# A change to a kernel

A Trainium2 kernel in raw Bass. Each change is traced through the code before it is run; then its result is given, and at the end why.

## The inputs

The reference program's inputs, by name, type and shape:

~~~text
x: float32 [6250, 512]
src: int32 [100000]
dst: int32 [100000]
L0_gnn_W1: float32 [512, 256]
L0_gnn_b1: float32 [256]
L0_gnn_W2: float32 [256, 512]
L0_gnn_b2: float32 [512]
L0_mix_kqv_w: float32 [512, 1536]
L0_mix_kqv_b: float32 [1536]
L0_mix_proj_w: float32 [512, 512]
L0_mix_proj_b: float32 [512]
L0_mix_n1_g: float32 [512]
L0_mix_n1_b: float32 [512]
L0_mix_n2_g: float32 [512]
L0_mix_n2_b: float32 [512]
L0_mix_mlp_w1: float32 [512, 512]
L0_mix_mlp_b1: float32 [512]
L0_mix_mlp_w2: float32 [512, 512]
L0_mix_mlp_b2: float32 [512]
L0_mix_w: float32 [256, 512]
L0_ffn_fc1_w: float32 [256, 512]
L0_ffn_fc1_b: float32 [256]
L0_ffn_fc2_w: float32 [256, 256]
L0_ffn_fc2_b: float32 [256]
~~~

## The kernel

This version passes the check below. Parts that the changes do not touch are left out, as marked.

~~~python
from contextlib import ExitStack
import numpy as np
import concourse.bass as bass
# ... lines 4 to 10 stand in the diff
HID, M, HL = 256, 256, 256
KC, KH = D // 128, HID // 128
RW = HID + 1
EDGE_ROWS, EDGE_COLS = P, E // P
COLS = 1024
PAIRS = E // 256 + NT
UNITS = PAIRS - STEPS
BP = 4
BATCHES = PAIRS // BP
RING = 3 * BP
DST_BITS, SRC_BITS = 13, 13
# ... lines 22 to 24 left out
UW = D + 3 * M
U_AT, F_AT, V_AT, RAW_WORDS = 0, UW, UW + KC * M, UW + KC * M + KC * D
GRAMS = ((0, 0, 128, 0, -0.5), (0, 128, 512, 128, -1.0), (1, 0, 128, 512, -0.5), (1, 128, 256, 640, -1.0),
# ... lines 28 to 36 stand in the diff
    return min(COLS, -(-EDGE_COLS // chunk) * chunk)
def turned(i):
    level, bit = SORT[i]
# ... lines 40 to 48 stand in the diff
        for count in stages:
            assert not any(turned(i) for i in range(at + 1, at + count))
            chunks.append((at, at + count))
            at += count
# ... lines 53 to 58 stand in the diff
BEFORE_SECOND = [sum(TURN) + sum(SECOND[:u]) for u in range(STEPS + 1)]
BEFORE_MLP = BEFORE_SECOND[STEPS] + BETWEEN
BEFORE_LAST = BEFORE_MLP + sum(MLP) + JOIN
# ... lines 62 to 69 left out
def units_before(n):
    return (n + 1) // 2 if n < NT else n - STEPS
# ... lines 72 to 77 left out
class Step:
    def __init__(self, phase, u):
        self.phase, self.u = phase, u
        self.j, self.s = u // 2, u % 2
        self.g = u + STEPS * max(0, phase - 1)
        self.n = self.g
        self.b, self.loads = self.n % 2, self.n // 2
def each_step(phase):
    return [Step(phase, u) for u in range(STEPS)]
def build_program(nc, d):
    ctx = ExitStack()
    with ctx:
        def sb(name, words, dt=F32):
            return ctx.enter_context(nc.sbuf_tensor("sb_" + name, [128, words], dt))
        def new_sem(name):
            return ctx.enter_context(nc.semaphore("s_" + name))
        events, counters = {}, []
        def sem(name):
            counters.append(new_sem(name))
            return counters[-1]
        def ev(name):
            if name not in events:
                events[name] = new_sem("ev_" + name)
            return events[name]
# ... lines 102 to 116 left out
        G_HIGH = sb("gelus_high", G_WORDS)
        sb("mlp1_place", STEP_WORDS + W2_HIGH_AT - G_HIGH_AT - G_WORDS)
        W2_HIGH = sb("mlp2_high", KC * D)
# ... lines 120 to 147 left out
        w2_grams, w2_folds, w2_values = ([f(v[:, at:end]) for v in w2_halves] for f, at, end in (
# ... lines 149 to 178 left out
        (mlp2_w, mlp2_low), (gnn2_w, gnn2_low), (_, gnn2_high) = same_place(KC, D), same_place(KH, D), same_place(KH, D)
        mlp2_high = by_chunk(W2_HIGH[:, :])
        hT_place, z_first = same_place(2 * KC * 2 * P)[0], [same_place(2, D)[0] for _ in range(3)]
        hT3 = hT_place.bitcast(F16).rearrange("p (s h c r) -> p s h c r", s=2, h=2, c=KC)
        accT, acc_low = same_place(KH, 2 * P)[1], same_place(KH, 2 * P)[1]
# ... lines 184 to 190 stand in the diff
        iota_g, past = in_edge(PAIRS), in_edge(PAIRS, dt=F16)
        tile_cols, shift_cols, shared_cols = (in_edge(128, dt=F16) for _ in range(3))
        key_bits = carver(EDGE)(COLS, dt=I32)
# ... lines 194 to 225 left out
        x_in = s1_(2, 2, D)
# ... lines 227 to 239 left out
        qpT, qpT_low = (G_HIGH[:, at:at + KH * 2 * P].rearrange("p (c r) -> p c r", c=KH) for at in (0, KH * 2 * P))
        pmat_high, pmat_low = (W2_HIGH[:, at:at + KH * D].rearrange("p (c n) -> p c n", c=KH) for at in (0, KH * D))
# ... lines 242 to 248 stand in the diff
        mlp1_high = halves_of(EDGE[:, 4 * PAIRS:4 * PAIRS + 3 * D // 2]) + halves_of(mlp1_w[:, 0, :])[1:]
# ... lines 250 to 252 left out
        x3, y3_odd, ll, llT, gT4 = s3_(2, 2, D), s3_(2, D), s3_(HL), s3_(2, P), s3_(2, P)
        Y3_ODD_AT = 4 * D
        s3_(160)
        xn4, dlt, quarter = s3_(D), s3_(HL), s3_(2, HL)
        s3_(256)
        degree_rows = s3_(2, P)
        s3_(256)
        h3, gT3 = s3_(2, D), s3_(KC, 2 * P)
        g_high, g_low = by_chunk(G_HIGH[:, :]), by_chunk(G_LOW[:, :])
# ... lines 262 to 268 stand in the diff
        bank = [ctx.enter_context(nc.psum_tensor(f"bank{i}", [128, 512], F32)) for i in range(6)]
        BA, BB, BC, BD, BE, BF = bank
        turn_bank = ctx.enter_context(nc.psum_tensor("turn_bank", [128, COLS], F32))
        BG, BH = turn_bank[:, 0:512], turn_bank[:, 512:1024]
        def x1_of(t, m):
            return ((BF, BG), (BA, BD))[t.u % 2][m][0:P, :]
# ... lines 275 to 282 left out
        x_d, out_d = rows(d["x"]), rows(d["out"])
        table = nc.dram_tensor("hidden_rows", [N, HID], F32).ap()
        y_d = nc.dram_tensor("y_rows", [N, D], F32).ap()
        z_d = rows(nc.dram_tensor("z_rows", [(P + 1) * NT, D], F32).ap())
        chunks = lambda t: t.rearrange("(c p) n -> p c n", p=128)
        kqv = chunks(d["L0_mix_kqv_w"])
        col = lambda t: t.rearrange("(c p) -> p c", p=128)
        w1_in, w2m_in = new_sem("mlp_w1_in"), new_sem("mlp_w2_in")
        pair = lambda name: [sem(name + "0"), sem(name + "1")]
        e_in, c_in, proj_in, late_in, rows_in = (sem(n) for n in (
            "edges_in", "sort_consts_in", "proj_in", "late_in", "late_rows_in"))
# ... lines 294 to 306 stand in the diff
        (h_rows, tr, h_t, feat, feat_c, r_up, ones_in, kadd, hk_mm, qn, qt, qtc,
         y_mm, y_read, zadd, z_ok, m_mm, hits, g_mm, g_add, x_high) = (sem(n) for n in (
# ... lines 309 to 311 left out
        r_high, r_low = sem("r_high_halves"), sem("r_low_halves")
        hT_high = sem("hT_high_halves")
        qt_low = sem("qT_low")
# ... lines 315 to 322 stand in the diff
        dve_own = [sem(f"dve_own{i}") for i in range(4)]
# ... lines 324 to 334 stand in the diff
                    return done, names.index(name) + 1
        block = ctx.enter_context(nc.Block())
        @block.sync
        def _(sp):
            def load_rows(t):
                sp.dma_start(x_in[0:P, t.b], x_d[:, t.u * 2:t.u * 2 + 2, :]).then_inc(x_ld[t.b], 16)
# ... lines 341 to 379 left out
            def store_y(t):
                sp.wait_ge(y_ok[t.s], t.j + 2)
                sp.dma_start(rows(y_d)[:, t.u * 2:t.u * 2 + 2, :], y_out[0:P, t.s]).then_inc(y_st[t.s], 16)
            def load_yd(u):
                sp.wait_ge(y_st[u % 2], 16 * (u // 2 + 1) + 1)
                sp.dma_start(y3[u % 3][0:P], rows(y_d)[:, 2 * u:2 * u + 2, :]).then_inc(y_ld[u % 3], 16)
            for t in each_step(2):
                if t.u + 2 < STEPS:
# ... lines 388 to 390 left out
                    load_x2(Step(2, t.u + 2))
# ... lines 392 to 397 stand in the diff
                    sp.wait_ge(*made("pmat_product"))
                    sp.dma_start(mlp1_w, chunks(d["L0_mix_mlp_w1"])).then_inc(w1_in, 16)
                elif t.u == 2:
                    sp.dma_start(mb2_bc[:, :], d["L0_mix_mlp_b2"].partition_broadcast(128)).then_inc(rows_in, 16)
                elif t.u == 12:
# ... lines 403 to 409 stand in the diff
                elif t.u == 1:
                    sp.wait_ge(zadd, STEPS - 1)
                    sp.wait_ge(h_rows, STEPS - 1)
                else:
                    sp.wait_ge(a_tr, t.u)
                    sp.wait_ge(deg_tr, t.u)
# ... lines 416 to 422 left out
            def load_z(u):
# ... lines 424 to 426 left out
                sp.dma_start(z4[k][0:P + 1], z_d[:, bass.ds(first_tile(u), 2), :]).then_inc(z_ld[k], 16)
            def store_out(u):
                k = SLOT[u]
                sp.wait_ge(o_ok, u + 2)
# ... lines 431 to 477 stand in the diff
            for t in steps[2:4]:
# ... lines 479 to 488 left out
        def _(pool):
# ... lines 490 to 527 left out
            def low_halves(t):
                pool.wait_ge(r_high, t.u + 2)
                high, low = parted_h[t.b][0:P, :, 0:HID], parted_h[t.b][0:P, :, HID:2 * HID]
# ... lines 531 to 543 left out
            def gathers(end):
                for r in range(issued[0], min(end, UNITS)):
                    if r == 0:
                        pool.wait_ge(k_mm, STEPS * 2 + 1)
                    if r >= RING:
                        pool.wait_ge(g_mm, last_pair(r - RING) + 2)
                    for h in (0, 1):
                        pool.indirect_dma_start(
                            out=ring[:, r % RING * 2 + h, 0:HID], out_offset=None, in_=table,
                            in_offset=bass.IndirectOffsetOnAxis(ap=row_of[:, first_pair(r), h:h + 1], axis=0)
                            ).then_inc(gathered[r % RING], 16)
                issued[0] = max(issued[0], min(end, UNITS))
            def roots(t):
                pool.wait_ge(var_ok, t.u + 2)
                pool.tensor_tensor(rs[0:P, t.s], ve[0:P, t.s], neg_half[0:P, :], ALU.pow).then_inc(rs_ok, 1)
# ... lines 559 to 567 stand in the diff
        @block.tensor
        def _(pe):
# ... lines 570 to 638 left out
            def gram_product(bk, t, m, grams):
                odd = lambda v: v.rearrange("p (b i) -> p b i", i=128)
                outs = (bk[0:P, :], bk[0:P, 128:128 + M], bk[0:P, 256:256 + M], odd(bk[0:P, :])[:, 1::2, :])
                for c in range(KC):
                    at, n = (0, D) if c == 0 else (D + (c - 1) * M, M)
                    first, second = (v[:, at:at + n].bitcast(F32R) if c < 3 else odd(v[:, at:at + n].bitcast(F32R)) for v in grams)
                    high, low = (v[:, t.b, c, m * P:(m + 1) * P].bitcast(F32R) for v in (xh, xl))
# ... lines 646 to 654 left out
            def k_products(t, m):
# ... lines 656 to 665 left out
                product((BB, BF)[m][0:P, :], t, m, lambda h, c: w1_rows[:, h, c, :].bitcast(F32R)).then_inc(w_mm, 1)
# ... lines 667 to 669 left out
            def turn_keys(i):
                pe.wait_ge(sort_ok, sort_ops(i) + 1)
                for b in range(8):
# ... lines 673 to 680 stand in the diff
                    for at, blocks in ((0, within), (1, in_last), (2, in_step)):
# ... lines 682 to 692 left out
                elif u in (SORTED + 3, SORTED + 4):
                    values, needs, done = ((dst_f, "picks", "pe_rows"), (src_f, "rows_read", "pe_lanes"))[u - SORTED - 3]
                    pe.wait_ge(ev(needs), 1)
                    for h, bk in enumerate((BG, BH)):
                        for q in range(4):
                            part = values[:, q * 256 + h * 128:q * 256 + (h + 1) * 128]
# ... lines 699 to 801 left out
            def phase2(t, last):
# ... lines 803 to 844 left out
                for m in (0, 1):
                    for c in range(KH):
                        high, low = (v[:, c, m * P:(m + 1) * P].bitcast(F32R) for v in (qpT, qpT_low))
# ... lines 848 to 857 left out
                elif t.u == 6:
                    mlp1_columns()
            pe.wait_ge(*made("hk"))
            pe.wait_ge(ev("v_split"), 1)
# ... lines 862 to 870 stand in the diff
            pe.wait_ge(*made("q_split"))
            for m in (0, 1):
                q_product(Step(2, 0), m)
                qw_product(Step(2, 0), m)
            groups(TURN[1])
            pe.wait_ge(*made("kptv"))
# ... lines 877 to 886 left out
            def features(t, i):
# ... lines 888 to 890 left out
                for c in (2 * i, 2 * i + 1):
                    out = bk[:, (c % 2) * 250:(c % 2) * 250 + 2 * P]
                    for k in range(KC):
                        high, low = (v[k][:, c * 128:(c + 1) * 128] for v in (mlp1_high, mlp1_low))
# ... lines 895 to 898 left out
            def mlp2(t, i):
                pe.wait_ge(g_split, t.u * 2 + i + 2)
                for m in (0, 1):
                    for k in (2 * i, 2 * i + 1):
                        high, low = (v[:, k, m * P:(m + 1) * P].bitcast(F32R) for v in (g_high, g_low))
# ... lines 904 to 908 left out
            def tail_weights():
                pe.wait_ge(ev_fc, 33)
                pe.wait_ge(feat_c, 2 * TAIL_TURN + 1)
                for i in range(2):
# ... lines 913 to 919 stand in the diff
                elif t.u == 1:
                    pe.wait_ge(feat_c, 2 * STEPS + 1)
                else:
                    pe.wait_ge(dl, t.u - 1)
# ... lines 924 to 929 left out
            def sums_product(bk, m, opened):
                for c in range(KH):
                    high, low = (v[:, c, m * P:(m + 1) * P].bitcast(F32R) for v in (accT, acc_low))
# ... lines 933 to 995 left out
            for a in range(STEPS):
# ... lines 997 to 1013 left out
                if a > 0:
# ... lines 1015 to 1021 stand in the diff
            pe.wait_ge(late_in, 5 * 16 + 1)
# ... lines 1023 to 1059 left out
        def _(act):
# ... lines 1061 to 1111 left out
            def q_kept(u):
# ... lines 1113 to 1115 left out
                elif u == 1:
                    act.wait_ge(*made("q_rest"))
                    kept("q_rest_kept", grams_to(gram_q, (None, None, BG), F32, GRAMS[6:8]))
            def r_rows(t):
                act.wait_ge(r_up, t.u * 2 + 3)
# ... lines 1121 to 1130 stand in the diff
                act.wait_ge(ex, t.g * 2 + 3)
                act.wait_ge(hk_mm, t.u + 1)
                for m in (0, 1):
                    mm = act.activation(kpn[0:P, m], kp[0:P, m], ACT.Copy, scale=s12[0:P, t.u * 2 + m:t.u * 2 + m + 1])
                mm.then_inc(kpn_ok, 1)
                if t.u < STEPS - 1:
# ... lines 1137 to 1142 stand in the diff
                    act.copy(w2_values[0].bitcast(F32R), v_raw).then_inc(ev("v_high"), 1)
            act.wait_ge(ev("rows_listed"), 1)
# ... lines 1145 to 1158 left out
            def hits_until(n):
                while next_hits[0] < BATCHES and BP * (next_hits[0] - 1) <= n:
                    one_hots(next_hits[0])
# ... lines 1162 to 1164 left out
            def roots(first, end, even, odd, done):
                act.wait_ge(y_ok[0], even + 1)
                act.wait_ge(y_ok[1], odd + 1)
                act.activation(tmp_a[0:P, first:end], mv[0:P, first:end, 1], ACT.Sqrt, bias=eps_c[0:P, 1:2]).then_inc(ev(done), 1)
            def norm_rows(t):
# ... lines 1170 to 1173 left out
                for m in (0, 1):
                    last = act.activation(h3[0:P, m], y3[t.u % 3][0:P, m], ACT.Identity,
                                          scale=s1[0:P, t.u * 2 + m:t.u * 2 + m + 1], bias=nm12[0:P, t.u * 2 + m:t.u * 2 + m + 1])
# ... lines 1177 to 1199 left out
            def gelus(t, i):
                act.wait_ge(feat, t.g * 2 + i + 2)
                act.wait_ge(m_mm, max(1, t.u * 2 + i))
                for c in (2 * i, 2 * i + 1):
                    mm = act.activation(gT3[:, c, :], (BA, BB)[i][:, (c % 2) * 250:(c % 2) * 250 + 250], ACT.Gelu,
                                        scale=mlp1_back[:, c:c + 1], bias=m1b[:, c:c + 1])
# ... lines 1206 to 1210 left out
            def copy_llT(t):
                act.wait_ge(ll_tr, t.u + 2)
                act.wait_ge(f1, t.u + 1)
                act.copy(llT.rearrange("p a b -> p (a b)"), BC[:, 0:2 * P]).then_inc(ll_t, 1)
            def copy_degrees(t):
                act.wait_ge(deg_tr, t.u + 2)
                act.copy(degree_rows[0:1].rearrange("p a b -> p (a b)"), BC[0:1, 0:2 * P]).then_inc(deg_ok, 1)
            def tail_gelus(t):
                act.wait_ge(f1, t.u + 2)
                act.wait_ge(f2, t.u + 1)
# ... lines 1221 to 1226 stand in the diff
                for m in (0, 1):
                    mm = act.activation(z[0:P, m], x1_of(t, m), ACT.Identity, scale=up[0:P, t.s, m:m + 1],
                                        bias=nm4[0:P, t.s, m:m + 1])
                mm.then_inc(xu, 1)
# ... lines 1231 to 1234 left out
            for a in range(STEPS):
# ... lines 1236 to 1242 left out
                    copy_hT(steps[a + 1])
                else:
# ... lines 1245 to 1252 stand in the diff
                    act.copy(mlp2_high.bitcast(F32R), mlp2_w).then_inc(made("mlp2_high")[0], 1)
                hits_until(ahead + sum(counts[0:2]))
                if a == 2:
# ... lines 1256 to 1274 stand in the diff
                hits_until(ahead + sum(counts[0:2]))
# ... lines 1276 to 1278 left out
        def _(dve):
            dve.wait_ge(ev("counters_set"), 1)
            n_self = [0]
            def seq(inst):
                n_self[0] += 1
                inst.then_inc(dve_self, 1)
                dve.wait_ge(dve_self, n_self[0] + 1)
            def ts(out, in0, a, op0, b=None, op1=ALU.bypass):
                seq(dve.tensor_scalar(out, in0, a, b, op0, op1))
# ... lines 1288 to 1295 left out
            def edge_keys():
# ... lines 1297 to 1305 left out
                dve.wait_ge(ev("blanks"), 2 * len({columns(i) for i in range(len(SORT))}))
                seq(dve.scalar_tensor_tensor(out=keys[0][0:P, 0:EDGE_COLS].bitcast(I32), in0=src_key[0:P], scalar=DST_BITS,
                                             in1=dst_i[0:P], op0=ALU.logical_shift_left, op1=ALU.bitwise_or))
            sort_n = [0]
# ... lines 1310 to 1317 stand in the diff
                    sort_op(dve.tensor_tensor(half(target, c, lo), a, b, op))
            def last_merge(lo, a_at, b_at, target):
# ... lines 1320 to 1322 left out
            def first_exchange(quarter, a_at, b_at, target):
                for down in (0, 1):
                    a, b = quarter(a_at, down, 0), quarter(b_at, down, 1)
                    plain, minus = (b, a) if down else (a, b)
                    for c, op in ((0, ALU.min), (1, ALU.max)):
                        sort_op(dve.scalar_tensor_tensor(out=quarter(target, down, c), in0=minus, scalar=-1.0, in1=plain,
# ... lines 1329 to 1343 stand in the diff
                    last_merge(lo, a_at, b_at, target)
                elif level == 10:
                    first_exchange(lambda v, down, c: v.rearrange("p (c h e) -> p c h e", c=2, e=2)[:, c, :, down],
                                   a_at, b_at, target)
                else:
                    first_exchange(lambda v, down, c: v.rearrange("p (h e c l) -> p h e c l", e=2, c=2, l=lo)[:, :, down, c],
                                   a_at, b_at, target)
# ... lines 1351 to 1357 stand in the diff
                seq(dve.tensor_tensor(raw, raw, bk[:, 0:n].unsqueeze(1).to_broadcast([128, KC, n]), ALU.subtract))
            def low_parts(t):
                dve.wait_ge(x_high, t.n + 2)
                dve.tensor_tensor(xl[:, t.b].bitcast(F32R), xt[:, t.b], xh[:, t.b], ALU.subtract).then_inc(split, 1)
# ... lines 1362 to 1446 left out
            class Chain:
                def __init__(self, s, per):
                    self.sem, self.per = s, per
                def start(self, t):
                    self.t, self.n = t, 0
                def __call__(self, inst):
                    self.n += 1
                    inst.then_inc(self.sem, 1)
                def wait(self):
                    dve.wait_ge(self.sem, self.t.u * self.per + self.n + 1)
            def next_step(t):
                return Step(t.phase, t.u + 1)
            def kqw_rows(t, m, bk, row, ready):
                dve.wait_ge(w_mm, t.g * 2 + ready + 1)
                dve.wait_ge(ex, t.g * 2 + 1)
                dve.scalar_tensor_tensor(out=kw[0:P, m], in0=bk, scalar=s12[0:P, t.u * 2 + m:t.u * 2 + m + 1],
                                         in1=row[0:P, :], op0=ALU.mult, op1=ALU.add).then_inc(w_ok, 1)
# ... lines 1464 to 1468 left out
                                         accum_out=hsq[0:P, m:m + 1]).then_inc(sq, 1)
# ... lines 1470 to 1478 stand in the diff
                    ts(key_bits, sorted_keys.bitcast(I32), 2 ** DST_BITS - 1, ALU.bitwise_and)
                    ts(dst_f.bitcast(F32R), key_bits, MIDDLE, ALU.subtract)
# ... lines 1481 to 1539 left out
            for t in each_step(1):
# ... lines 1541 to 1546 left out
                for m in (0, 1):
# ... lines 1548 to 1551 left out
                    dve.wait_ge(r_high, t.u + 1)
                    dve.scalar_tensor_tensor(out=rt[0:P, m], in0=(BB, BF)[m][0:P, 0:HID], scalar=s1[0:P, t.u * 2 + m:t.u * 2 + m + 1],
                                             in1=b1_bc[0:P, :], op0=ALU.mult, op1=ALU.add).then_inc(r_up, 1)
                    if last:
# ... lines 1556 to 1570 stand in the diff
                    dve.drain().then_inc(ev("v_split"), 1)
# ... lines 1572 to 1585 left out
            dve.wait_ge(k_mm, STEPS * 2 + 1)
# ... lines 1587 to 1594 stand in the diff
            seq(dve.tensor_tensor(w2_halves[1][:, 0:V_AT].bitcast(F32R), raw_q[:, 0:V_AT], w2_halves[0][:, 0:V_AT], ALU.subtract))
# ... lines 1596 to 1674 left out
            def phase2(t, more, last):
# ... lines 1676 to 1726 left out
                elif t.u == 7:
                    mlp1_halves()
            for t in each_step(2):
# ... lines 1730 to 1736 stand in the diff
                seq(mm)
                seq(dve.tensor_copy(gnn2_high.bitcast(F32R), gnn2_w))
                dve.tensor_tensor(gnn2_low.bitcast(F32R), gnn2_w, gnn2_high, ALU.subtract)
                seq(dve.tensor_scalar(fb2_bc[:, :], fb2_bc[:, :], 0.5, None, ALU.mult))
                dve.drain().then_inc(ev("w2_scaled"), 1)
# ... lines 1742 to 1749 stand in the diff
                own3(dve.tensor_tensor(z, z, mb2_bc[0:P, :].unsqueeze(1).to_broadcast([P, 2, D]),
                                       ALU.add))
            def split_mlp2():
                dve.wait_ge(*made("mlp2_high"))
                dve.tensor_tensor(mlp2_low.bitcast(F32R), mlp2_w, mlp2_high, ALU.subtract).then_inc(made("mlp2_split")[0], 1)
            def split_gelus(t, i):
                part = lambda v: v[:, 2 * i:2 * i + 2, :].rearrange("p a b -> p (a b)")
                dve.wait_ge(feat_c, t.u * 2 + i + 2)
                seq(dve.tensor_copy(part(g_high).bitcast(F32R), part(gT3)))
                dve.tensor_tensor(part(g_low).bitcast(F32R), part(gT3), part(g_high), ALU.subtract).then_inc(g_split, 1)
# ... lines 1760 to 1766 stand in the diff
            def sums_low(t):
                dve.wait_ge(a_t, t.u + 2)
                dve.tensor_tensor(acc_low.rearrange("p a b -> p (a b)").bitcast(F32R), sums_bank(t)[:, 0:500],
                                  accT.rearrange("p a b -> p (a b)"), ALU.subtract).then_inc(a_low, 1)
            def x1_rows(t):
# ... lines 1772 to 1784 left out
                own4.wait()
                dve.tensor_scalar(ve[0:P, t.s], mv4[0:P, t.s, :, 1], EPS1, None, ALU.add).then_inc(var_ok, 1)
            def ll_rows(t):
                z = z_of(t)
                dve.wait_ge(rs_ok, t.u + 2)
# ... lines 1790 to 1798 stand in the diff
                cols = t4[0:P].rearrange("p (c m) -> p c m", m=2)
                dve.wait_ge(ll_tr, t.u + 1)
                dve.scalar_tensor_tensor(out=ll[0:P], in0=cols[:, :, 0], scalar=nms[0:P, t.s:t.s + 1], in1=cols[:, :, 1],
                                         op0=ALU.add, op1=ALU.add).then_inc(llr, 1)
                dve.wait_ge(llr, t.u + 2)
                own4(dve.scalar_tensor_tensor(out=quarter[0:P, t.s], in0=ll[0:P], scalar=-0.25, in1=fb2_bc[0:P, :],
                                              op0=ALU.mult, op1=ALU.add))
                own4.wait()
            def out_rows(t):
# ... lines 1808 to 1812 left out
                dve.wait_ge(xu, t.u + 2)
# ... lines 1814 to 1816 left out
                mm.then_inc(o_ok, 1)
            steps = each_step(0)
            for a in range(STEPS):
# ... lines 1820 to 1826 stand in the diff
                add_groups(counts[0])
# ... lines 1828 to 1880 left out
    low = np.clip(np.floor(at).astype(np.int32), 0, D // 2 - 2)
    w = at - low.astype(np.float32)
    interp = np.zeros((D, D // 2), np.float32)
    interp[np.arange(D), low] = np.float32(1) - w
# ... lines 1885 to 1905 left out
~~~

## The check

Each version is built for the chip and then run in the instruction-level simulator with its race detector on. The run must end, and the outputs must be finite and agree with the reference within bounds. A version can fail by a data race, a semaphore race, a deadlock, NaN or inf, wrong values, a read of memory that it has not written, or a refusal by the build. The simulator fills memory that was never written with NaN and refuses most reads of bytes that still belong to an earlier tile. The race detector takes semaphore waits and drains, with what follows from them, as order. Queue order serves between TensorE's matmuls and transposes, except in the row-tile case below; on another engine it does not order a compute instruction's write after an earlier compute instruction's read, whatever the distance. It also counts as data races, when nothing orders them, two engines on one PSUM bank and 32-partition quadrant, reads included; two matmuls from different row tiles of one tiling mode into one bank and quadrant; and two Pool instructions in which different Q7 cores both read or both write the same 16 partitions, the cores being counted from each operand's start partition. A wait on an engine's compute instruction covers its earlier compute instructions. Most reads of SBUF or PSUM bytes last written under another tensor's name are refused, padding included.

## Change 1, to the kernel above

~~~diff
--- before.py
+++ after.py
@@ -4,7 +4,7 @@
 from concourse import mybir
 F32, F32R, F16, BF16, I32 = (mybir.dt.float32, mybir.dt.float32r, mybir.dt.float16, mybir.dt.bfloat16,
                               mybir.dt.int32)
-ALU, ACT = mybir.AluOpType, mybir.ActivationFunctionType
+ALU, ACT, AXIS = mybir.AluOpType, mybir.ActivationFunctionType, mybir.AxisListType
 N, D, E = 6250, 512, 100000
 P, NT = 125, 50
 STEPS = NT // 2
@@ -28,9 +28,9 @@
          (1, 256, 384, 768, -0.5), (1, 384, 512, 896, -1.0), (2, 0, 128, 1024, -1.0), (2, 128, 256, 1152, -0.5))
 EPS1, EPS2, EPS_ATTN = 1e-5, 1e-3, 1e-8
 assert PAIRS % BP == 0 and EDGE_ROWS * EDGE_COLS == E
-SORT = [(level, bit) for level in range(1, 18) for bit in reversed(range(level))]
+SORT = [(level, bit) for level in range(1, 18) for bit in reversed(range(level)) if level < 17 or bit >= 8]
 def sort_ops(i):
-    return sum((4 if bit == level - 1 and level < 17 else 2) + turned(k) for k, (level, bit) in enumerate(SORT[:i]))
+    return sum(4 if bit == level - 1 and level < 17 else 2 for level, bit in SORT[:i])
 def columns(i):
     level = SORT[i][0]
     chunk = 2 << level
@@ -40,9 +40,9 @@
     return level >= 10 and bit in (level - 1, 6)
 PRESORT = 5
 SORT_DEAL = ((15, 1), (5, 3), (2, 6), (3, 3), (2, 3), (6, 1), (4, 0), (7, 0), (3, 2), (5, 2), (5, 1),
-             (2, 5), (4, 3), (2, 3), (2, 3), (3, 2), (2, 5), (9, 0), (3, 4), (1, 4), (3, 2), (3, 4))
+             (2, 5), (4, 3), (2, 3), (2, 3), (3, 2), (2, 5), (6, 0), (3, 3), (4, 3), (6, 0), (0, 0))
 SORTED = len(SORT_DEAL)
-TURNED_LATE = (6, 11, 12, 13, 15, 16, 17, 19, 20, 21)
+TURNED_LATE = (19,)
 def sort_schedule():
     at, chunks = PRESORT, []
     for stages in SORT_DEAL:
@@ -53,6 +53,17 @@
     assert at == len(SORT) and SORTED == STEPS - 3
     return chunks
 SORT_PARTS = sort_schedule()
+def turned_part(part):
+    if part < len(SORT_PARTS) and SORT_PARTS[part][0] < SORT_PARTS[part][1] and turned(SORT_PARTS[part][0]):
+        return SORT_PARTS[part][0]
+def turns_before(i):
+    return sum(turned(k) for k in range(i))
+def low_span(i):
+    level, bit = SORT[i]
+    across = level >= 10 and bit >= 7
+    return 2 ** bit if not across else 2 ** (bit - 10) if bit >= 10 else 128 * 2 ** (bit - 7)
+def span_half(v, c, lo):
+    return v.rearrange("p (h c l) -> p h c l", c=2, l=lo)[:, :, c]
 def spread(count, parts):
     return [count * (i + 1) // parts - count * i // parts for i in range(parts)]
 TURN, SECOND, BETWEEN, MLP, JOIN, TAIL_TURN = (6, 14, 16), [14, 10, 9, 8] + [7] * (STEPS - 4), 4, [10] + [6] * (STEPS - 1), 6, 2
@@ -184,7 +195,7 @@
         fc1e, fc2_w = (STEP[:, at:at + 2 * HL].rearrange("p (a b) -> p a b", b=HL) for at in (STEP_WORDS - 2 * D, STEP_WORDS - D))
         edge = carver(EDGE)
         keys = [edge(COLS), edge(COLS)]
-        last_bits, last_tile = edge(4, dt=I32), edge(4)
+        last_bits, last_tile, last_keys = edge(4, dt=I32), edge(4), edge(4)
         within, in_last, iota_p = edge(4, NT, dt=F16), edge(4, NT, dt=F16), edge(P)
         in_step, rank_cols = edge(4, NT, dt=F16), edge(8)
         in_edge = carver(EDGE)
@@ -242,7 +253,9 @@
         vb_k = by_chunk(words(kpn))
         n1b_row, n1g_row = words(kw), words(kps)
         unused = [halves[0][:, 0:D], halves[0][:, D:2 * D], words(kp), words(rt)]
-        hk, kptv = x_in[:, 0].rearrange("p a (b c) -> p (a b) c", c=M), x_in[:, 1].rearrange("p a (b c) -> p (a b) c", c=M)
+        kptv = x_in[:, 1].rearrange("p a (b c) -> p (a b) c", c=M)
+        hk_high = [W2_HIGH[:, k * M:(k + 1) * M] for k in range(KC)]
+        hk_low = [G_HIGH[:, k * M:(k + 1) * M] for k in range(3)] + [W2_HIGH[:, KC * M:(KC + 1) * M]]
         mlp1_w = proj_w
         halves_of = lambda v: [v[:, at:at + D // 2].bitcast(F16) for at in range(0, v.shape[1], D // 2)]
         mlp1_squares = [ATT[:, RAW_WORDS + 2 * D:RAW_AT], EDGE[:, 4 * PAIRS:4 * PAIRS + D], halves[0][:, D:2 * D], halves[1][:, D:2 * D]]
@@ -262,7 +275,7 @@
         ve, rs, up, nm4, mv4, nms = s3_(2, 2), s3_(2, 2), s3_(2, 2), s3_(2, 2), s3_(2, 2, 2), s3_(2)
         t4 = s3_(D)
         y3 = [halves[1].rearrange("p (a b) -> p a b", b=D), y3_odd, z_first[1]]
-        z3 = [x3[:, 0], x3[:, 1], z_first[2]]
+        z3 = [x3[:, 0], x3[:, 1], z_first[2], z_first[0]]
         z4 = z_first + [x3[:, 0], x3[:, 1], y3[0], y3[1]]
         z_of = lambda t: z4[SLOT[t.u]]
         interp, fc1_t = (v.rearrange("p a (b c) -> p (a b) c", c=HL) for v in (z4[0], mlp1_w[:, 2:4, :]))
@@ -294,13 +307,14 @@
         gnn_in, r_in, kt_in, w_in, w2_in, v_in, iota_in = (new_sem(n) for n in (
             "r_weights_in", "norm_weights_in", "k_weights_in", "k_rows_in", "q_weights_in", "v_weights_in", "slot_numbers_in"))
         x_ld, x2_ld, xt_ld = (pair(n) for n in ("x_in", "x2_in", "xT_in"))
-        x3_ld, y_ld, z_st = ([sem(f"{n}{k}") for k in range(3)] for n in ("x3_in", "y_in", "z_stored"))
+        y_ld = [sem(f"y_in{k}") for k in range(3)]
+        x3_ld, z_st = ([sem(f"{n}{k}") for k in range(4)] for n in ("x3_in", "z_stored"))
         acc_ld = pair("sums_in")
         r_st, y_st = (pair(n) for n in ("r_stored", "y_stored"))
         z_ld, o_st = ([sem(f"{n}{k}") for k in range(7)] for n in ("z_in", "out_stored"))
         gathered = [new_sem(f"gathered{k}") for k in range(RING)]
         st_sum, st_mean, st_sq, scaled = (sem(n) for n in ("stat_sums", "stat_means", "stat_squares", "row_scales"))
-        sort_ok, sort_tr = sem("sort_exchanges"), sem("keys_transposed")
+        sort_ok, sort_tr, keys_ok = sem("sort_exchanges"), sem("keys_transposed"), sem("lower_keys_copied")
         split, k_mm, w_mm, w_ok, sq, ex, v_mm, kpn_ok = (sem(n) for n in (
             "x_split", "kq_products", "kqw_products", "kqw_rows", "kq_squared", "exps",
             "v_products", "kp_scaled"))
@@ -315,8 +329,8 @@
         g_split = sem("gelus_split")
         a_tr, a_t, a_low, a_mm = sem("acc_transposed"), sem("accT"), sem("accT_low"), sem("w2_products")
         y_ok = pair("y_rows")
-        deg_tr, deg_ok, x1_ok, var_ok, rs_ok, llr, ll_tr, ll_t, f1, gl, f2, dl, xu, o_ok = (sem(n) for n in (
-            "degrees_transposed", "degree_rows", "x1_closed", "x1_variances", "x1_inverse_roots", "ll_rows", "ll_transposed", "llT", "fc1",
+        deg_tr, deg_ok, x1_ok, var_ok, rs_ok, xn_ok, llr, ll_tr, ll_t, f1, gl, f2, dl, xu, o_ok = (sem(n) for n in (
+            "degrees_transposed", "degree_rows", "x1_closed", "x1_variances", "x1_inverse_roots", "x1_halves_scaled", "ll_rows", "ll_transposed", "llT", "fc1",
             "gelu", "fc2", "delta", "x1_scaled", "out_rows"))
         ev_fc = sem("fc_in")
         dve_self, pool_self = sem("dve_self"), sem("pool_self")
@@ -324,11 +338,11 @@
         weights_products, weights_steps, weights_copies = (
             new_sem(n) for n in ("weights_products", "weights_steps", "weights_copies"))
         made_by_pe = ("gnn1_mean", "gnn1_norms", "k_folds", "k_grams", "r_back", "q_folds", "q_grams", "q_rest", "v_means",
-                      "hk_sums", "k_sums", "kptv_product", "pmat_product", "mlp_bias", "mlp1_norms", "mlp1_columns")
+                      "hk_sums", "k_sums", "kptv_product", "pmat_product", "mlp_bias", "mlp1_norms", "mlp1_columns", "fc1_product")
         made_by_dve = ("n1_columns", "gnn1_squares", "k_gained", "r_scales", "q_gained", "r_down", "gnn1_split", "k_split",
                        "q_row", "v_centred", "hk", "q_split", "kptv", "pmat", "mlp1_squares", "mlp1_scales",
                        "mlp1_columns_read", "mlp1_split", "mlp2_split")
-        made_by_act = ("k_folds_high", "k_grams_high", "q_folds_kept", "q_grams_kept", "q_rest_kept", "mlp2_high")
+        made_by_act = ("k_folds_high", "k_grams_high", "q_folds_kept", "q_grams_kept", "q_rest_kept", "mlp2_high", "fc1_halved")
         def made(name):
             for done, names in ((weights_products, made_by_pe), (weights_steps, made_by_dve), (weights_copies, made_by_act)):
                 if name in names:
@@ -392,6 +406,9 @@
                 if t.u == STEPS - 2:
                     sp.wait_ge(*made("mlp1_split"))
                     load_yd(0)
+                    sp.wait_ge(w_mm, 4 * STEPS + 1)
+                    load_yd(2)
+                    sp.dma_start(mlp2_w, chunks(d["L0_mix_mlp_w2"])).then_inc(w2m_in, 16)
                 if t.u < STEPS - 1:
                     store_y(t)
                 if t.u == 1:
@@ -403,7 +420,7 @@
                     sp.wait_ge(*made("mlp1_split"))
                     sp.dma_start(fc1_t, chunks(d["fc1_t"])).then_inc(ev_fc, 16)
             def load_xd(u):
-                sp.dma_start(z3[u % 3][0:P], x_d[:, 2 * u:2 * u + 2, :]).then_inc(x3_ld[u % 3], 16)
+                sp.dma_start(z3[u % 4][0:P], x_d[:, 2 * u:2 * u + 2, :]).then_inc(x3_ld[u % 4], 16)
             def fetch_sums(t):
                 if t.u == 0:
                     sp.wait_ge(tr, 2 * STEPS + 1)
@@ -431,47 +448,49 @@
                 sp.dma_start(out_d[:, bass.ds(first_tile(u), 2), :], z4[k][0:P]).then_inc(o_st[k], 16)
             def store_z(t):
                 sp.wait_ge(z_ok, t.u + 2)
-                sp.dma_start(z_d[1:P + 1, t.u * 2:t.u * 2 + 2, :], z3[t.u % 3][0:P]).then_inc(z_st[t.u % 3], 16)
+                sp.dma_start(z_d[1:P + 1, t.u * 2:t.u * 2 + 2, :], z3[t.u % 4][0:P]).then_inc(z_st[t.u % 4], 16)
             def z_stored(t):
-                sp.wait_ge(z_st[t.u % 3], 16 * (t.u // 3 + 1) + 1)
+                sp.wait_ge(z_st[t.u % 4], 16 * (t.u // 4 + 1) + 1)
             def late_io(a):
                 if a + 3 < STEPS:
                     sp.wait_ge(zadd, a + 2)
                     sp.wait_ge(h_rows, a + 2)
                     load_yd(a + 3)
-                if 2 <= a and a + 1 < STEPS:
-                    z_stored(steps[a - 2])
-                    load_xd(a + 1)
+                if a == TAIL_TURN:
+                    sp.wait_ge(*made("fc1_product"))
+                    load_xd(3)
                 if a == STEPS - 2:
                     fetch_sums(steps[0])
                     fetch_sums(steps[1])
                 if a > 0:
                     store_z(steps[a - 1])
+                if 2 <= a and a + 2 < STEPS:
+                    z_stored(steps[a - 2])
+                    load_xd(a + 2)
                 if a == 2:
                     sp.wait_ge(y_st[0], 16 * 13 + 1)
                     sp.wait_ge(y_st[1], 16 * 12 + 1)
                     for m in (0, 1):
                         sp.dma_start(degree_rows[1:P + 1, m], d["c_ident"][0:P, 0:P]).then_inc(late_in, 16)
                     sp.dma_start(z_d[0], d["L0_gnn_b2"].partition_broadcast(NT)).then_inc(late_in, 16)
+                if a == 4:
+                    sp.dma_start(gnn2_w, chunks(d["L0_gnn_W2"])).then_inc(late_in, 16)
+                    sp.dma_start(fc2_w, chunks(d["fc2_t"])).then_inc(late_in, 16)
             steps = each_step(0)
             sp.wait_ge(v_mm, STEPS + 1)
             load_yd(1)
             load_xd(0)
-            sp.dma_start(mlp2_w, chunks(d["L0_mix_mlp_w2"])).then_inc(w2m_in, 16)
-            load_yd(2)
+            store_y(Step(2, STEPS - 1))
             load_xd(1)
+            sp.wait_ge(w_ok, 4 * STEPS + 1)
+            sp.dma_start(interp, chunks(d["c_interp"])).then_inc(ev_fc, 16)
             load_xd(2)
-            store_y(Step(2, STEPS - 1))
-            sp.dma_start(gnn2_w, chunks(d["L0_gnn_W2"])).then_inc(late_in, 16)
-            sp.wait_ge(w_ok, 4 * STEPS + 1)
-            sp.dma_start(fc2_w, chunks(d["fc2_t"])).then_inc(late_in, 16)
-            sp.dma_start(interp, chunks(d["c_interp"])).then_inc(ev_fc, 16)
             for a in range(STEPS):
                 late_io(a)
             store_z(steps[STEPS - 1])
-            sp.wait_ge(ev("pe_fc1"), 1)
+            sp.wait_ge(*made("fc1_product"))
             sp.wait_ge(late_in, 5 * 16 + 1)
-            for t in steps[-3:]:
+            for t in steps[-4:]:
                 z_stored(t)
             for u in range(5):
                 load_z(u)
@@ -559,9 +578,10 @@
             steps = each_step(0)
             for a in range(STEPS):
                 gathers(units_before(BEFORE_MLP + sum(MLP[:a])) + RING)
-            gathers(units_before(BEFORE_LAST - JOIN) + RING)
+            gathers(units_before(BEFORE_LAST - spread(JOIN, 3)[2]) + RING)
             roots(steps[0])
-            for b in range(STEPS - 1):
+            roots(steps[1])
+            for b in range(1, STEPS - 1):
                 gathers(units_before(BEFORE_LAST + sum(LAST[:b])) + RING)
                 roots(steps[b + 1])
             gathers(UNITS)
@@ -673,8 +693,10 @@
                     mm = pe.transpose(turn_bank[:, b * 128:(b + 1) * 128], keys[i % 2][:, b * 128:(b + 1) * 128], ident[:, :])
                 mm.then_inc(sort_tr, 1)
             def turn_for(part):
-                if part < len(SORT_PARTS) and SORT_PARTS[part][0] < SORT_PARTS[part][1] and turned(SORT_PARTS[part][0]):
-                    turn_keys(SORT_PARTS[part][0])
+                if part == 2 * (SORTED - 1):
+                    turn_keys(len(SORT))
+                elif turned_part(part) is not None:
+                    turn_keys(turned_part(part))
             def sort_part(u):
                 if u == SORTED + 1:
                     pe.wait_ge(ev("within"), 1)
@@ -862,9 +884,10 @@
             for c in range(KC):
                 bk = (BC, BD)[c // 2][:, (c % 2) * M:(c % 2 + 1) * M]
                 for k in range(KC):
-                    for h in (0, 1):
-                        pe.matmul(bk, w2_values[h][:, k, c * 128:(c + 1) * 128], hk[:, k, :],
-                                  start=k == 0 and h == 0, stop=False)
+                    high, low = (w2_values[h][:, k, c * 128:(c + 1) * 128].bitcast(F32R) for h in (0, 1))
+                    pe.matmul(bk, high, hk_high[k].bitcast(F32R), start=k == 0, stop=False)
+                    pe.matmul(bk, high, hk_low[k].bitcast(F32R), start=False, stop=False)
+                    pe.matmul(bk, low, hk_high[k].bitcast(F32R), start=False, stop=False)
                 mm = pe.matmul(bk, bv_bc[0:1, c * 128:(c + 1) * 128], ks_bc[0:1, :], start=False, stop=True)
             mm.then_inc(made("kptv_product")[0], 1)
             groups(TURN[0])
@@ -913,7 +936,7 @@
                     for k in range(i, i + 3):
                         mm = pe.matmul(BB[:, i * HL:(i + 1) * HL], interp[:, k, i * 128:(i + 1) * 128], fc1_t[:, k, :],
                                        start=k == i, stop=k == i + 2)
-                mm.then_inc(ev("pe_fc1"), 1)
+                mm.then_inc(made("fc1_product")[0], 1)
             def acc_transposes(t):
                 if t.u == 0:
                     pe.wait_ge(h_t, 2 * STEPS + 1)
@@ -1015,7 +1038,7 @@
                     mlp2(steps[a - 1], 1)
                 groups(counts[2])
                 if a == TAIL_TURN:
-                    pe.wait_ge(ev("a_fc1"), 1)
+                    pe.wait_ge(*made("fc1_halved"))
                 features(steps[a], 1)
                 groups(counts[3])
             joint = spread(JOIN, 3)
@@ -1121,10 +1144,16 @@
                 act.activation(acc[0:P, t.u * 2:t.u * 2 + 2, 0:HID], rt[0:P], ACT.Relu)
                 act.wait_ge(r_st[t.b], 16 * (t.u // 2) + 1)
                 act.activation(parted_h[t.b][0:P, :, 0:HID], rt[0:P], ACT.Relu).then_inc(r_high, 1)
+            def lower_keys(part):
+                i = turned_part(part)
+                if i is not None:
+                    act.wait_ge(sort_tr, turns_before(i) + 2)
+                    act.copy(span_half(keys[i % 2], 0, low_span(i)), span_half(turn_bank[:, :], 0, low_span(i))).then_inc(keys_ok, 1)
             for t in each_step(1):
                 if t.u + 1 < STEPS:
                     high_parts(next_step(t), w_mm, t.u * 2)
                 act.wait_ge(scaled, t.u + 2)
+                lower_keys(2 * t.u)
                 if t.u == STEPS - 1:
                     r_rows(t)
                 exps(t, lambda t: act.wait_ge(kadd, t.u + 1))
@@ -1137,6 +1166,7 @@
                     r_rows(t)
                 if 0 < t.u < STEPS - 1:
                     stats(next_step(t))
+                lower_keys(2 * t.u + 1)
                 q_kept(t.u)
                 if t.u == STEPS - 3:
                     act.wait_ge(*made("v_centred"))
@@ -1221,6 +1251,10 @@
                 for h in (0, 1):
                     mm = act.activation(gT4[:, h, :], fc1_out[:, h * P:(h + 1) * P], ACT.Gelu, bias=f1b[:, h:h + 1])
                 mm.then_inc(gl, 1)
+            def scaled_half(t):
+                act.wait_ge(rs_ok, t.u + 2)
+                act.wait_ge(llr, t.u + 1)
+                act.activation(xn4[0:P], x1_of(t, 1), ACT.Copy, scale=rs[0:P, t.s, 1:2]).then_inc(xn_ok, 1)
             def scaled_rows(t):
                 act.wait_ge(llr, t.u + 2)
                 z = z_of(t)
@@ -1245,8 +1279,8 @@
                     copy_accT(steps[0])
                 gelus(steps[a], 0)
                 if a == TAIL_TURN:
-                    act.wait_ge(ev("pe_fc1"), 1)
-                    act.activation(fc1e.rearrange("p a b -> p (a b)"), BB[:, :], ACT.Copy, scale=0.5).then_inc(ev("a_fc1"), 1)
+                    act.wait_ge(*made("fc1_product"))
+                    act.activation(fc1e.rearrange("p a b -> p (a b)"), BB[:, :], ACT.Copy, scale=0.5).then_inc(made("fc1_halved")[0], 1)
                 if a == 0:
                     act.wait_ge(w2m_in, 16)
                     act.wait_ge(y_read, 2 * STEPS + 1)
@@ -1256,19 +1290,22 @@
                     roots(EARLY, NT, 13, 12, "other_roots")
             gelus(steps[STEPS - 1], 1)
             copy_accT(steps[1])
-            hits_until(BEFORE_LAST - JOIN)
+            hits_until(BEFORE_LAST - JOIN + spread(JOIN, 3)[0])
             for u in range(3):
                 copy_degrees(steps[u])
-                if u == 1:
-                    hits_until(BEFORE_LAST)
+                if u < 2:
+                    hits_until(BEFORE_LAST - (spread(JOIN, 3)[2], 0)[u])
             for b in range(STEPS):
                 ahead, counts = BEFORE_LAST + sum(LAST[:b]), spread(LAST[b], 4)
                 if b == 0:
                     copy_accT(steps[2])
+                    scaled_half(steps[0])
                     scaled_rows(steps[0])
                 copy_llT(steps[b])
                 if 0 < b and b + 2 < STEPS:
                     copy_accT(steps[b + 2])
+                if b + 1 < STEPS:
+                    scaled_half(steps[b + 1])
                 tail_gelus(steps[b])
                 if b + 3 < STEPS:
                     copy_degrees(steps[b + 3])
@@ -1310,8 +1347,7 @@
             def sort_op(inst):
                 sort_n[0] += 1
                 inst.then_inc(sort_ok, 1)
-            def half(v, c, lo):
-                return v.rearrange("p (h c l) -> p h c l", c=2, l=lo)[:, :, c]
+            half = span_half
             def exchange(lo, a_at, b_at, target):
                 a, b = half(a_at, 0, lo), half(b_at, 1, lo)
                 for c, op in ((0, ALU.min), (1, ALU.max)):
@@ -1329,15 +1365,13 @@
                                                          op0=ALU.mult, op1=op))
             def sort_stage(i):
                 level, bit = SORT[i]
-                across = level >= 10 and bit >= 7
-                lo = 2 ** bit if not across else 2 ** (bit - 10) if bit >= 10 else 128 * 2 ** (bit - 7)
+                lo = low_span(i)
                 dve.wait_ge(sort_ok, sort_n[0] + 1)
                 a_at, b_at, target = (keys[k % 2][:, 0:columns(i)] for k in (i, i, i + 1))
                 if turned(i):
-                    dve.wait_ge(sort_tr, (level - 10) * 2 + (bit == 6) + 2)
+                    dve.wait_ge(sort_tr, turns_before(i) + 2)
+                    dve.wait_ge(keys_ok, turns_before(i) + 2)
                     b_at = turn_bank[:, :]
-                    sort_op(dve.tensor_copy(half(a_at, 0, lo), half(b_at, 0, lo)))
-                    dve.wait_ge(sort_ok, sort_n[0] + 1)
                 if bit < level - 1:
                     exchange(lo, a_at, b_at, target)
                 elif level == 17:
@@ -1351,7 +1385,7 @@
             def sort_stages(first, last):
                 for i in range(first, last):
                     sort_stage(i)
-            sorted_keys = keys[len(SORT) % 2]
+            sorted_keys = turn_bank[:, :]
             def level_start(level):
                 return level * (level - 1) // 2
             def centre(raw, bk, n):
@@ -1470,9 +1504,9 @@
             own1 = Chain(dve_own[0], 1)
             def rank_part(u):
                 if u == SORTED:
-                    dve.wait_ge(sort_ok, sort_n[0] + 1)
-                    last_keys = sorted_keys.bitcast(I32).rearrange("p (q c) -> p q c", c=256)[:, :, 255]
-                    ts(last_bits, last_keys, SRC_BITS + 7, ALU.logical_shift_right)
+                    dve.wait_ge(sort_tr, turns_before(len(SORT)) + 2)
+                    seq(dve.tensor_reduce(last_keys, sorted_keys.rearrange("p (q c) -> p q c", c=256), AXIS.X, ALU.max))
+                    ts(last_bits, last_keys.bitcast(I32), SRC_BITS + 7, ALU.logical_shift_right)
                     ts(last_tile, last_bits, float(KEY_BASE), ALU.subtract)
                     ts(key_bits, sorted_keys.bitcast(I32), DST_BITS, ALU.logical_shift_right, 2 ** SRC_BITS - 1, ALU.bitwise_and)
                     ts(src_f.bitcast(F32R), key_bits, MIDDLE, ALU.subtract)
@@ -1556,15 +1590,15 @@
                         rank_part(SORTED + 4)
                         square_sums(t, m, (BA, BE)[m], x_in[:, t.b])
                 sort_part(2 * t.u)
-                if t.u == SORTED:
-                    rank_part(SORTED + 1)
+                if t.u in (SORTED - 1, SORTED):
+                    rank_part(t.u + 1)
                 dve.wait_ge(ex, t.g * 2 + 3)
                 dve.wait_ge(kadd, t.u + 1)
                 dve.tensor_tensor(kps[0:P], kps[0:P], kp[0:P], ALU.add).then_inc(kadd, 1)
                 sort_part(2 * t.u + 1)
                 q_and_v(t.u)
-                if SORTED <= t.u + 1 < STEPS:
-                    rank_part((SORTED, SORTED + 2, SORTED + 3)[t.u + 1 - SORTED])
+                if SORTED <= t.u < STEPS - 1:
+                    rank_part((SORTED + 2, SORTED + 3)[t.u - SORTED])
                 if t.u == STEPS - 2:
                     dve.wait_ge(ev("v_high"), 1)
                     seq(dve.tensor_tensor(w2_values[1].bitcast(F32R), v_raw, w2_values[0], ALU.subtract))
@@ -1587,8 +1621,11 @@
             dve.memset(ring_h[:, :, ONE], 1.0).then_inc(ones_in, 1)
             dve.wait_ge(*made("k_sums"))
             dve.wait_ge(*made("hk_sums"))
+            dve.wait_ge(r_high, STEPS + 1)
             for i, bk in ((0, BC), (1, BD)):
-                dve.tensor_copy(hk[:, 2 * i:2 * i + 2, :].rearrange("p a b -> p (a b)"), bk[:, :])
+                seq(dve.tensor_copy(W2_HIGH[:, i * D:(i + 1) * D].bitcast(F32R), bk[:, :]))
+                for k in (2 * i, 2 * i + 1):
+                    dve.tensor_tensor(hk_low[k].bitcast(F32R), bk[:, (k % 2) * M:(k % 2 + 1) * M], hk_high[k], ALU.subtract)
             dve.tensor_copy(ks_bc[:, :], BF[:, 0:M])
             dve.drain().then_inc(made("hk")[0], 1)
             dve.wait_ge(ev("q_high"), 1)
@@ -1730,7 +1767,7 @@
                 phase2(t, t.u < STEPS - 2, t.u == STEPS - 1)
             own3, own4 = Chain(dve_own[2], 1), Chain(dve_own[3], 8)
             def late_weights():
-                dve.wait_ge(late_in, 2 * 16 + 1)
+                dve.wait_ge(late_in, 5 * 16 + 1)
                 dve.wait_ge(rows_in, 6 * 16 + 1)
                 for c in range(KH):
                     mm = dve.tensor_scalar(gnn2_w[:, c, :], gnn2_w[:, c, :], r_down[:, c:c + 1], None, ALU.mult)
@@ -1742,8 +1779,8 @@
             dve.wait_ge(rows_in, 6 * 16 + 1)
             def skip_rows(t):
                 own3.start(t)
-                z = z3[t.u % 3][0:P]
-                dve.wait_ge(x3_ld[t.u % 3], t.u // 3 * 16 + 17)
+                z = z3[t.u % 4][0:P]
+                dve.wait_ge(x3_ld[t.u % 4], t.u // 4 * 16 + 17)
                 dve.wait_ge(y_ld[t.u % 3], t.u // 3 * 16 + 17)
                 dve.tensor_tensor(z, z, y3[t.u % 3][0:P], ALU.add).then_inc(zadd, 1)
                 dve.wait_ge(zadd, t.u + 2)
@@ -1760,7 +1797,7 @@
             def z_rows(t):
                 own3.wait()
                 dve.wait_ge(m_mm, 2 * t.u + 3)
-                z = z3[t.u % 3][0:P]
+                z = z3[t.u % 4][0:P]
                 for m, bk in ((0, BC), (1, BD)):
                     mm = dve.tensor_tensor(z[:, m], z[:, m], bk[0:P, :], ALU.add)
                 mm.then_inc(z_ok, 1)
@@ -1790,9 +1827,9 @@
                 own4(dve.scalar_tensor_tensor(out=nm4[0:P, t.s], in0=mv4[0:P, t.s, :, 0], scalar=-1.0, in1=rs[0:P, t.s],
                                               op0=ALU.mult, op1=ALU.mult))
                 dve.tensor_scalar(up[0:P, t.s], rs[0:P, t.s], 1.0, None, ALU.add)
-                own4(dve.tensor_scalar(xn4[0:P], x1_of(t, 1), rs[0:P, t.s, 1:2], None, ALU.mult))
                 own4.wait()
                 dve.tensor_scalar(nms[0:P, t.s:t.s + 1], nm4[0:P, t.s, 0:1], nm4[0:P, t.s, 1:2], 2.0, ALU.add, ALU.mult)
+                dve.wait_ge(xn_ok, t.u + 2)
                 own4(dve.scalar_tensor_tensor(out=t4[0:P], in0=x1_of(t, 0), scalar=rs[0:P, t.s, 0:1],
                                               in1=xn4[0:P], op0=ALU.mult, op1=ALU.add))
                 own4.wait()
@@ -1820,7 +1857,7 @@
                 counts = spread(MLP[a], 4)
                 if a == 4:
                     scales(EARLY, NT, "other_roots", "other_scales")
-                elif a == 3:
+                elif a == 7:
                     late_weights()
                 if a > 0:
                     split_gelus(steps[a - 1], 1)
~~~

### Trace

1. The diff, in its order.
 - `AXIS` is imported. SORT drops level 17, bits 7 to 0. `sort_ops` no longer counts turned copies.
 - `SORT_DEAL` and `TURNED_LATE` change. `turned_part`, `turns_before`, `low_span` and `span_half` are new.
 - `last_keys` joins the edge area. `hk` becomes `hk_high` and `hk_low`, in W2_HIGH and G_HIGH.
 - `z3` has a fourth slot, `z_first[0]`, with four semaphores each for `x3_ld` and `z_st`. `keys_ok` and `xn_ok` are new; `fc1_product` and `fc1_halved` replace two events.
 - SP moves `mlp2_w`, `load_yd(2)`, `gnn2_w`, `fc2_w` and the `load_xd` calls.
 - Pool calls `roots(steps[1])` early.
 - PE turns the final keys and multiplies split `hk` values.
 - ACT gains `lower_keys` and `scaled_half`; some hit batches move.
 - DVE drops its key copy, reads `turn_bank` as sorted keys, splits hk, waits five late loads at a == 7, and drops the `xn4` scaling with its `own4` call.

2. Is the sort schedule consistent? SORT had 153 entries and loses 8, giving 145. The deal rows sum to 16+8+8+6+5+7+4+7+5+7+6+7+7+5+5+5+7+6+6+7+6+0 = 140, and PRESORT adds 5, so `at == len(SORT)` holds. Its 22 rows give SORTED = 22 = STEPS - 3. Turned stages are 45, 48, 55, 59, 66, 71, 78, 84, 91, 98, 105, 113, 120, 129, 136. The part boundaries run 43, 45, 48, 54, 55, 59, 59, 66, 66, 69, 71, 76, 78, 83, 84, 86, 91, 95, 98, 100, 103, 105, 108, 111, 113, 115, 120, 126, 126, 129, 132, 136, 139, 145. Each turned stage starts a nonempty part, so the assertion holds.

3. Does the final turn read the right buffer? Stage 144 targets `keys[(i + 1) % 2]` = keys[1]. `turn_keys(len(SORT))` reads `keys[145 % 2]` = keys[1]. There are 15 earlier turns, so DVE waits for `turns_before(145) + 2` = 17. That is the sixteenth increment over a start of 1. Stopping at bit 8 leaves each group of 256 unordered inside, and `tensor_reduce(... ALU.max)` over c=256 takes the largest key instead of column 255. The two agree.

4. Can `lower_keys` race? For i=45, ACT waits `sort_tr` at 2. The PE turn first waits `sort_ops(45) + 1`, so stage 44's writes to keys[1] are done, and the transposes that read keys[1] are complete. ACT writes the lower halves; DVE waits `keys_ok` 2 before its exchange. ACT and DVE therefore do not read the turn bank together at a turned stage. The last awaited turned stage, 136, has `turns_before` 14 and waits 16 on both. The counts close.

5. hk split. The high copy passes through `seq`, which waits for completion before `hk_low[k]` reads `hk_high[k]`. For i=0 the highs are W2_HIGH words 0 to 511; for i=1, 512 to 1023. The fourth low occupies 1024 to 1279, within KC*D = 2048. Three lows occupy 768 words of G_HIGH. The drain before `made("hk")` covers all subtractions. The added `r_high` wait is for a value that 25 ACT increments over the initial 1 meet.

6. Four-slot z3. Loads 0, 1, 2 come before the loop. Load 3 goes to `z_first[0]`, which held interp, after `fc1_product`. At a=2, SP waits `z_st[0]` at 17 and loads x into slot 0 for u=4, so the DVE wait for u=4 is 1*16+17 = 33, the second transfer. At a=22 it loads u=24 into slot 0 after z_stored(20), which waits 16*6+1 = 97, six stores. Could the later `load_z(0)` overwrite slot 3? `for t in steps[-4:]` waits on all four slots' stores first. This closes.

7. Late weights. At a=2 SP issues three `late_in` increments and at a=4 two more, reaching 1+80 = 81. DVE waits 5*16+1 = 81 at a == 7. SP's a=4 needs earlier DVE steps only, so there is no cycle in the printed lines.

8. `scaled_half`. ACT waits `rs_ok` at u+2 and `llr` at u+1, reads `x1_of(t, 1)` and writes xn4. DVE waits `xn_ok` at u+2 before t4 reads xn4. The previous t4 read of xn4 precedes the `llr` increment, which is issued after an `own4.wait()` covering t4. Bank use differs between m=0 and m=1. The data order is good.

9. The removed `own4`. The class increments its semaphore once per call and waits with `self.t.u * self.per + self.n + 1`. `own3, own4 = Chain(dve_own[2], 1), Chain(dve_own[3], 8)` is untouched context. Is the count per step still 8? Before, the calls printed in `ll_rows` were nm4, xn4, t4 and quarter, four in all. Now they are nm4, t4 and quarter, three. The rest lies in `x1_rows`, and perhaps `out_rows`, whose middles are left out, but no hunk alters a call there.

10. Could the earlier count have been other than 8? With fewer than 8, step u=1 would wait for increments that never come, and the passing version would hang. With 9, by u=24 the waits would be 24 short of the needed value. The nm4 write, then the nms read of it behind `own4.wait()`, would be unordered. The Trainium skill's VectorE page, "The DRAIN you can't avoid", says that same-engine order does not make a read after a write safe, and the check counts it. So the passing count was 8 per step, and it is now 7.

11. Run by hand, with the semaphore starting at 1. Step 0 has base 0: each wait asks n+1 after n increments, and passes. After step 0 the semaphore is 8. In step 1, after n calls, it holds 8+n, while `own4.wait()` asks 1*8 + n + 1 = 9+n. It is one short. DVE stands at that wait, and the next increment is behind it in DVE's own queue. Only DVE calls feed `dve_own[3]`, so no other engine can supply it. Could a reordered step, with x1_rows(1) issued before ll_rows(0), save it? The total issued before any step-1 wait would be no greater, so the shortfall remains.

12. Effects of that stop: `var_ok` follows an `own4.wait()` in `x1_rows`, so Pool's `roots(steps[1])` waits for ever, then ACT's `scaled_half(steps[1])` on `rs_ok`, then PE and the SP stores.

13. Weighing. The sort, hk, z3 and xn4 orders close by their printed waits. The left-out lines could hide a bank conflict in the earlier `lower_keys` or key-turn timing, but nothing printed shows one. The certain fault is the own4 chain: 7 increments against a stride of 8, first met in the tail at step 1. The forecast is a hang.

Verdict before the run: it deadlocks (chance of passing: 4 in 100).

### Result

The version deadlocked.

~~~text
DeadlockException: Deadlock detected!
simulate(): machine quiescent with 10 timeline(s) still parked — deadlock:
  Core 0: DVE waits for an instruction of its own.
  Core 0: DVE is stuck at I-25571 (TensorScalarPtr, kernel.py:1818): s_dve_own3 (Sem231) is 10 and must be >= 11. DVE I-25571 (TensorScalarPtr, kernel.py:1818) would add 1, but DVE is stuck at it; 165 more instructions would add to it.
  Core 0: SP is stuck at I-860 (TensorLoad, kernel.py:439): s_out_rows (Sem224) is 1 and must be >= 2. DVE I-25611 (TensorTensor, kernel.py:1853) would add 1, but comes 19 instructions after I-25571, where DVE is stuck; 24 more instructions would add to it.
  Core 0: ACT is stuck at I-18366 (EventSemaphore, just before kernel.py:1257): s_x1_inverse_roots (Sem214) is 2 and must be >= 3. PL I-4773 (TensorTensor, kernel.py:577) would add 1, but PL is stuck at it; 23 more instructions would add to it.
  Core 0: PL is stuck at I-4773 (TensorTensor, kernel.py:577): s_x1_variances (Sem213) is 2 and must be >= 3. DVE I-25575 (TensorScalarPtr, kernel.py:1823) would add 1, but comes 3 instructions after I-25571, where DVE is stuck; 23 more instructions would add to it.
  Core 0: PE is s
~~~

## Trying a fix

Step 11 found this: `s_dve_own3` is `dve_own[3]`. At the second call of tail step 1 it holds 1 + 7 + 2 = 10, while the wait asks 1*8 + 2 + 1 = 11. The stride must be 7. SP, ACT and PL wait behind DVE; PE's line is cut.

~~~diff
--- before.py
+++ after.py
@@ -1766,5 +1766,5 @@
             for t in each_step(2):
                 phase2(t, t.u < STEPS - 2, t.u == STEPS - 1)
-            own3, own4 = Chain(dve_own[2], 1), Chain(dve_own[3], 8)
+            own3, own4 = Chain(dve_own[2], 1), Chain(dve_own[3], 7)
             def late_weights():
                 dve.wait_ge(late_in, 5 * 16 + 1)
~~~

With stride 7 the step 1 wait asks 10, which the semaphore reaches, and each later base matches the increments made. The `xn4` write stays ordered by `xn_ok`, and its reuse by `llr`. `own3` keeps its single call per step. The remaining risk is a second fault in the tail behind the stop, such as a bank conflict around ACT's earlier read of `x1_of(t, 1)`; the printed waits make that unlikely. Chance of passing: 88 in 100.

The patched version passed the check.

The pass confirms that the stride was the fault and that the check finds no second fault behind the stop. The patch cures it: each `own4.wait()` again asks for the increments made, and no order is added and no part of the change given up. The whole change ran together, so no other hunk is proven alone. The patched version was not run on a chip.

## Why change 1 failed

The rule comes from the code: `Chain.wait` asks for `self.t.u * self.per + self.n + 1`, so `per` must equal the number of `own4(...)` calls in one step. Before the change the `xn4` scaling in `ll_rows` was one of eight such calls, so the two were equal. A chip would hang too, since the value asked for is never reached (not run).

The trace in hindsight. The forecast was right. Steps 9 to 11 decided it: the removed call, the unchanged 8, and the wait one short in step 1. Step 10 inferred the count of 8 without the left-out middle of `x1_rows`, from what a stride too large or too small would do. The message bears it out: 9 increments made, the stuck one and "165 more" give 175 = 7 * 25. The patched version, which differs only in the stride, shows that the sort, hk, `z3` and `xn4` orders hold under the check.

To carry over. When a change adds, moves or removes an instruction that increments a counting semaphore, recount the increments per step against any stride constant in the waits, here the 8 in `Chain(dve_own[3], 8)`, and run the second step by hand.
